# A change to a kernel

A Trainium2 kernel in raw Bass. Each change is traced through the code before it is run; then its result is given, and at the end why.

## The inputs

From the reference program:

~~~python
kernel_name = 'mk_sandwich_d2_jaxref_r8_7dfe58'
~~~

The reference program's inputs, by name, type and shape:

~~~text
L0_attn_hidden_states: float32 [1, 1024, 512]
L0_attn_Wq: float32 [512, 512]
L0_attn_Wk: float32 [128, 512]
L0_attn_Wv: float32 [128, 512]
L0_attn_Wo: float32 [512, 512]
L0_ffn_gate_w: int32 [512, 1792]
L0_ffn_gate_z: int32 [4, 1792]
L0_ffn_gate_s: float32 [4, 1792]
L0_ffn_up_w: int32 [512, 1792]
L0_ffn_up_z: int32 [4, 1792]
L0_ffn_up_s: float32 [4, 1792]
L0_ffn_down_w: int32 [1792, 512]
L0_ffn_down_z: int32 [14, 512]
L0_ffn_down_s: float32 [14, 512]
L1_attn_in_proj_w: float32 [18560, 512]
L1_attn_conv_w: float32 [10240, 1, 4]
L1_attn_conv_b: float32 [10240]
L1_attn_dt_bias: float32 [128]
L1_attn_A_log: float32 [128]
L1_attn_D: float32 [128]
L1_attn_norm_w: float32 [8192]
L1_attn_out_proj_w: float32 [512, 8192]
L1_ffn_W_gate: float32 [1376, 512]
L1_ffn_W_up: float32 [1376, 512]
L1_ffn_W_down: float32 [512, 1376]
~~~

## The kernel

This version passes the check below. Parts that the changes do not touch are left out, as marked.

~~~python
from contextlib import ExitStack
import numpy as np
import concourse.bass as bass
from concourse import mybir
F32 = mybir.dt.float32
# ... lines 6 to 11 stand in the diff
NT = S // P
KD = D // P
HALF = 512
NH, NKV, HD = 32, 8, 16
# ... lines 16 to 23 stand in the diff
GH = MH // MG
CT = GC // P
TAPS = 4
NORMS = 4
def build_program(nc, a, out):
    ctx = ExitStack()
    def sem(name):
        return ctx.enter_context(nc.semaphore(name))
# ... lines 32 to 38 left out
    pA, pB, pC, pD = (psum(n, [P, 2 * HALF]) for n in ("pA", "pB", "pC", "pD"))
    x_res = sb("x_res", [P, NT, D])
    xT = sb("xT", [P, KD, S])
    y_acc = sb("y_acc", [P, NT, D])
    ident = sb("ident", [P, P])
    tri_le = sb("tri_le", [P, P])
    tri_gt = sb("tri_gt", [P, P])
    ones = sb("ones", [P, P])
    stats = sb("stats", [P, NT, 6])
    mean_var = sb("mean_var", [P, NT, 2])
    var_eps = sb("var_eps", [P, NT])
    std = sb("std", [P, NT])
    rstd = sb("rstd", [P, NT])
    with ExitStack() as st:
# ... lines 53 to 77 stand in the diff
        q_gu_z = s_("q_gu_z", [P, 2, 2, KD, P], I32)
        q_gu_s = s_("q_gu_s", [P, 2, 2, KD, P])
        q_d_i = s_("q_d_i", [P, 2, D], I32)
        q_d_z = s_("q_d_z", [P, 2, D], I32)
        q_d_s = s_("q_d_s", [P, 2, D])
        w_gu = s_("w_gu", [P, 2, 2, KD, P])
        w_d = s_("w_d", [P, 2, D])
# ... lines 85 to 87 left out
        s_ = allocator(st)
# ... lines 89 to 121 left out
    x_loaded = sem("x_loaded")
    const_loaded = sem("const_loaded")
    dve_step = sem("dve_step")
    var_ready = sem("var_ready")
    std_ready = sem("std_ready")
# ... lines 127 to 147 stand in the diff
    probsT_ready = sem("probsT_ready")
    heads_ready = sem("heads_ready")
    inv_ready = sem("inv_ready")
    heads_used = sem("heads_used")
    ao_turned = sem("ao_turned")
# ... lines 153 to 156 left out
    def dve_linker(dve):
        count = [0]
        def link(ins):
            count[0] += 1
            ins.then_inc(dve_step, 1)
            dve.wait_ge(dve_step, count[0])
        return link
    def dve_stats(dve, link, src, n):
# ... lines 165 to 170 left out
        nc.vector.tensor_scalar(var_eps[:, :], mean_var[:, :, 1], EPS, None, ALU.add).then_inc(var_ready, 1)
        dve.wait_ge(std_ready, n + 1)
        link(nc.vector.reciprocal(rstd[:, :], std[:, :]))
    def dve_norm_into(dve, link, n_stats, n_norm):
        dve_stats(dve, link, x_res, n_stats)
        for t in range(NT):
            nc.vector.tensor_scalar(y_acc[:, t, :], x_res[:, t, :], mean_var[:, t, 0:1], rstd[:, t:t + 1],
                                    ALU.subtract, ALU.mult).then_inc(xn_ready, 1)
# ... lines 179 to 190 left out
    def pe_turn_x(pe, n):
        for t in range(NT):
# ... lines 193 to 195 left out
            dst = pA[:, (t % 2) * HALF:(t % 2 + 1) * HALF]
# ... lines 197 to 199 left out
    def act_copy_xT(act, n):
        for t in range(NT):
            act.wait_ge(xn_turned, n * NT + t + 1)
            src = pA[:, (t % 2) * HALF:(t % 2 + 1) * HALF].rearrange("p (k c) -> p k c", k=KD)
            nc.scalar.activation(xT[:, :, t * P:(t + 1) * P], src, ACT.Copy).then_inc(xT_ready, 1)
    x_final = sem("x_final")
# ... lines 206 to 232 stand in the diff
        pe.wait_ge(xT_ready, NT)
        for t in range(NT):
            if t >= 2:
                pe.wait_ge(v_copied, t - 1)
            dst = pB[:, (t % 2) * HALF:(t % 2) * HALF + P]
            for k in range(KD):
                last = nc.tensor.matmul(dst, xT[:, k, t * P:(t + 1) * P], w_v[:, k, :],
# ... lines 240 to 305 stand in the diff
            if t >= 2:
                pe.wait_ge(wo_copied, t - 1)
            dst = pB[:, (t % 2) * HALF:(t % 2 + 1) * HALF]
            for k in range(KD):
                last = nc.tensor.matmul(dst, xT[:, k, t * P:(t + 1) * P], w_o[:, k, :],
                                        start=(k == 0), stop=(k == KD - 1))
            last.then_inc(wo_done, 1)
    def attn_act(act):
        act_std(act, 0)
        act_copy_xT(act, 0)
        for t in range(NT):
            act.wait_ge(v_ready, t + 1)
# ... lines 318 to 347 stand in the diff
        for t in range(NT):
            act.wait_ge(ao_turned, t + 1)
            src = pA[:, (t % 2) * HALF:(t % 2 + 1) * HALF].rearrange("p (k c) -> p k c", k=KD)
            nc.scalar.activation(xT[:, :, t * P:(t + 1) * P], src, ACT.Copy).then_inc(ao_ready, 1)
        for t in range(NT):
            act.wait_ge(wo_done, t + 1)
            nc.scalar.activation(y_acc[:, t, :], pB[:, (t % 2) * HALF:(t % 2 + 1) * HALF], ACT.Copy).then_inc(wo_copied, 1)
        act_std(act, 1)
# ... lines 356 to 429 stand in the diff
        names = ("gu_raw_used", "d_raw_used", "gu_ready", "d_ready", "gu_used",
                 "d_used", "gate_ready", "silu_ready", "up_ready", "h_ready", "down_ready", "added", "dq_step")
        sems = {s: sem(f"{name}_{s}") for s in names}
        for s in ("gu_loaded", "d_loaded"):
            sems[s] = [sem(f"{name}_{s}_{p}") for p in ("even", "odd")]
        return dict(sems, nf=nf, quant=quant, gu=w_gu_src, d=w_d_src, norm=norm, pairs=(nf - 1) // 2)
    def ffn_steps(eng, f, step, first, tail):
# ... lines 437 to 440 left out
        for it in range(2 * f["pairs"] + 1, f["nf"]):
            tail(it, it % 2, it // 2)
    def ffn_loads(sp, f):
        gu_free = f["gu_raw_used"] if f["quant"] else f["gu_used"]
        d_free = f["d_raw_used"] if f["quant"] else f["d_used"]
        def load(it, par, nth):
# ... lines 447 to 458 left out
            if f["quant"]:
                sp.dma_start(q_d_i[:, par], f["d"][bass.ds(it, 1)].rearrange("a p n -> (a p) n"))\
                    .then_inc(f["d_loaded"][par], 16)
                sp.dma_start(q_d_z[:, par], a["d_z"][bass.ds(it, 1)].to_broadcast([P, D])).then_inc(f["d_loaded"][par], 16)
                sp.dma_start(q_d_s[:, par], a["d_s"][bass.ds(it, 1)].to_broadcast([P, D])).then_inc(f["d_loaded"][par], 16)
# ... lines 464 to 467 left out
    def ffn_pe(pe, f):
# ... lines 469 to 483 left out
        def down(it, par, nth):
# ... lines 485 to 489 left out
            for t in range(NT):
                pe.wait_ge(f["added"], it * NT + t + 1)
                ps = (pC, pD)[t // 2 % 2][:, (t % 2) * HALF:(t % 2 + 1) * HALF]
                nc.tensor.matmul(ps, ff_h[:, par, t * P:(t + 1) * P], w_d[:, par, :], start=True, stop=True)\
                    .then_inc(f["down_ready"], 1)
        def step(it, par, nth):
            gate_up(it, par, nth)
            down(it - 1, 1 - par, nth - 1 + par)
        ffn_steps(pe, f, step, lambda: gate_up(0, 0, 0), step)
        down(f["nf"] - 1, (f["nf"] - 1) % 2, (f["nf"] - 1) // 2)
    def ffn_act(act, f):
        act_copy_xT(act, f["norm"])
        credit(act, f["silu_ready"], 1)
        def silu(it, par, nth):
            act.wait_ge(f["gate_ready"], it + 1)
            act.wait_ge(f["h_ready"], it + 1)
            nc.scalar.activation(ff_gate[:, :], pA[:, :], ACT.Silu).then_inc(f["silu_ready"], 1)
        ffn_steps(act, f, silu, lambda: silu(0, 0, 0), silu)
    def ffn_dve(dve, f, link):
# ... lines 509 to 517 left out
        def unpack_gu(it, par, nth):
            if f["quant"]:
# ... lines 520 to 527 left out
                dve.sem_inc(f["gu_raw_used"], 1)
# ... lines 529 to 544 left out
        def add_down(it, par):
            for t in range(NT):
                dve.wait_ge(f["down_ready"], it * NT + t + 1)
                ps = (pC, pD)[t // 2 % 2][:, (t % 2) * HALF:(t % 2 + 1) * HALF]
# ... lines 549 to 556 left out
        def step(it, par, nth):
            hidden(it, par)
            unpack_gu(it + 1, 1 - par, nth + par)
            add_down(it - 1, 1 - par)
            unpack_d(it + 1, 1 - par, nth + par)
# ... lines 562 to 570 left out
    NC = CT + 2
# ... lines 572 to 589 left out
        for dst, src in ((w_dt[:, :, :], "w_dt"), (dt_bias[:, :], "dt_bias"), (a_neg[:, :], "a_log"),
                         (d_skip[:, :], "d_skip")):
# ... lines 592 to 608 left out
    def mamba_pe(pe):
# ... lines 610 to 618 left out
        for ps, tri in ((pB, tri_le), (pC, tri_gt), (pD, ones)):
# ... lines 620 to 626 left out
        with pe.Fori(0, MG) as g:
# ... lines 628 to 636 left out
            def turn_hs(c):
                ps = (pB, pC)[c % 2]
# ... lines 639 to 675 left out
            for z in range(NT):
# ... lines 677 to 700 left out
                for j in range(NQ):
# ... lines 702 to 706 left out
                    ps = pA[:, 0:HALF] if j % 2 else pD[:, HALF:2 * HALF]
# ... lines 708 to 731 left out
    def mamba_act(act):
# ... lines 733 to 742 left out
        for dst, ps in ((e_start, pB), (e_end, pC), (e_chunk, pD)):
# ... lines 744 to 753 left out
        with act.Fori(0, MG) as g:
# ... lines 755 to 768 left out
            for c in range(NC):
# ... lines 770 to 774 left out
                dst = conv_out[:, c % 2, :] if c < CT else (bT, cT)[c - CT][:, :]
# ... lines 776 to 793 left out
            for z in range(NT):
# ... lines 795 to 806 left out
                for j in range(NQ):
# ... lines 808 to 810 left out
                    ps = pA[:, 0:HALF] if j % 2 else pD[:, HALF:2 * HALF]
# ... lines 812 to 852 left out
    def mamba_dve(dve, link):
# ... lines 854 to 882 left out
        with dve.Fori(0, MG) as g:
            dve.wait_ge(m["conv_w_loaded"], 16 * (g + 1))
            for c in range(NC):
# ... lines 886 to 891 left out
                own = (g * NC + c) * (TAPS - 1)
                nc.vector.tensor_scalar(o, conv_in[:, c % 2, TAPS - 1:TAPS - 1 + S], w_conv[:, c, TAPS - 1:TAPS],
                                        w_conv[:, c, TAPS:TAPS + 1], ALU.mult, ALU.add).then_inc(m["conv_step"], 1)
                for k in range(TAPS - 2, -1, -1):
                    dve.wait_ge(m["conv_step"], own + TAPS - 1 - k)
                    ins = nc.vector.scalar_tensor_tensor(out=o, in0=conv_in[:, c % 2, k:k + S],
# ... lines 898 to 906 left out
            def variance(z):
                dve.wait_ge(m["sq_ready"], g * NT + z + 1)
                nc.vector.tensor_scalar(ssq[:, :], ssq[:, :], 1.0 / GC, EPS, ALU.mult, ALU.add).then_inc(m["v_ready"], 1)
# ... lines 910 to 917 left out
            for z in range(NT):
# ... lines 919 to 923 left out
                for j in range(NQ):
                    n = (g * NT + z) * NQ + j + 1
                    dve.wait_ge(m["decay_ready"], n + 2)
                    nc.vector.tensor_tensor(decay[:, j % 2], decay[:, j % 2],
                                            cb[:, :].rearrange("p (a l) -> p a l", a=1).to_broadcast([P, QH, P]),
                                            ALU.mult).then_inc(m["mix_ready"], 1)
                steps = (g * NT + z) * 3
                if z:
                    dve.wait_ge(m["y_off_raw"], g * (NT - 1) + z)
                    if z == NT - 1:
                        dve.sem_inc(m["bc_used"], 1)
                    nc.vector.tensor_tensor(by_head(y_off[:, :]), by_head(pC[:, :]), bcast(heads(e_start, z, g), MP),
                                            ALU.mult).then_inc(m["y_off_read"], 1)
# ... lines 937 to 939 left out
                nc.vector.tensor_tensor(y_tok[:, :], pB[:, :], y_tok[:, :], ALU.add).then_inc(m["y_read"], 1)
                dve.wait_ge(m["y_read"], g * NT + z + 2)
                if z:
                    nc.vector.tensor_tensor(y_tok[:, :], y_tok[:, :], y_off[:, :], ALU.add).then_inc(m["y_step"], 1)
                    dve.wait_ge(m["y_step"], g * (NT - 1) * 2 + 2 * z - 1)
                dve.wait_ge(m["gate_silu"], g * NT + z + 2)
                nc.vector.tensor_tensor(y_tok[:, :], y_tok[:, :], gate_s[:, :], ALU.mult).then_inc(m["g_ready"], 1)
                if z:
                    add_out(z - 1)
                if z < NT - 1:
                    if z:
                        nc.vector.tensor_tensor(by_head(state[:, :]), by_head(state[:, :]),
                                                bcast(heads(e_chunk, z, g), MP), ALU.mult).then_inc(m["y_step"], 1)
                        dve.wait_ge(m["y_step"], g * (NT - 1) * 2 + 2 * z)
                        dve.wait_ge(m["state_raw"], g * (NT - 1) + z + 1)
                        nc.vector.tensor_tensor(state[:, :], pC[:, :], state[:, :], ALU.add).then_inc(m["state_ready"], 1)
                    else:
                        dve.wait_ge(m["state_raw"], g * (NT - 1) + z + 1)
                        nc.vector.tensor_copy(state[:, :], pC[:, :]).then_inc(m["state_ready"], 1)
                else:
                    dve.sem_inc(m["y_step"], 1)
            variance(NT - 1)
            add_out(NT - 1)
            dve.sem_inc(m["out_w_used"], 1)
        dve.wait_ge(m["out_added"], MG * NT + 1)
    @block.sync
    def _(sp):
# ... lines 967 to 976 left out
    def _(pe):
# ... lines 978 to 982 left out
    def _(act):
# ... lines 984 to 993 left out
    def _(pool):
# ... lines 995 to 997 left out
    def _(dve):
        link = dve_linker(dve)
# ... lines 1000 to 1009 left out
        dve.sem_inc(x_final, 1)
    ctx.close()
def rope_constants():
    inv = (1.0 / np.float32(10000.0) ** (np.arange(0, HD, 2, dtype=np.float32) / HD)).astype(np.float32)
    freqs = np.outer(np.arange(S, dtype=np.float32), inv).astype(np.float32)
    emb = np.concatenate([freqs, freqs], axis=-1)
    sign = np.where(np.arange(HD) < HD // 2, -1.0, 1.0).astype(np.float32)
    cos, sin = np.zeros((2, P, S), np.float32)
    for h in range(REP):
# ... lines 1019 to 1024 stand in the diff
    cos, sin = rope_constants()
    r = np.arange(P)
    arrays = {
        "x": x.reshape(NT, P, D).transpose(1, 0, 2),
# ... lines 1029 to 1035 stand in the diff
    w_qk = np.zeros((NKV, P, 4, KD, P), np.float32)
    q = wq.T.reshape(D, NKV, REP, HD)
    k = wk.T.reshape(D, NKV, HD)
    for g in range(NKV):
        for h in range(REP):
            c = slice(2 * HD * h, 2 * HD * h + HD)
            for m, w in enumerate((q[:, g, h], q[:, g, h][:, half], k[:, g], k[:, g][:, half])):
# ... lines 1043 to 1093 left out
~~~

## The check

Each version is built for the chip and then run in the instruction-level simulator with its race detector on. The run must end, and the outputs must be finite and agree with the reference within bounds. A version can fail by a data race, a semaphore race, a deadlock, NaN or inf, wrong values, a read of memory that it has not written, or a refusal by the build. The simulator fills memory that was never written with NaN and refuses most reads of bytes that still belong to an earlier tile. The race detector takes semaphore waits and drains, with what follows from them, as order. Queue order serves between TensorE's matmuls and transposes, except in the row-tile case below; on another engine it does not order a compute instruction's write after an earlier compute instruction's read, whatever the distance. It also counts as data races, when nothing orders them, two engines on one PSUM bank and 32-partition quadrant, reads included; two matmuls from different row tiles of one tiling mode into one bank and quadrant; and two Pool instructions in which different Q7 cores both read or both write the same 16 partitions, the cores being counted from each operand's start partition. A wait on an engine's compute instruction covers its earlier compute instructions. Most reads of SBUF or PSUM bytes last written under another tensor's name are refused, padding included.

## Change 1, to the kernel above

~~~diff
--- before.py
+++ after.py
@@ -6,6 +6,8 @@
 I32 = mybir.dt.int32
 ALU = mybir.AluOpType
 ACT = mybir.ActivationFunctionType
+AX = mybir.AxisListType
+BF16 = mybir.dt.bfloat16
 P = 128
 S = 1024
 D = 512
@@ -16,8 +18,20 @@
 REP = NH // NKV
 TOPK = 128
 ROUNDS = TOPK // 8
+UNITS = NT * REP
+SELECTING = UNITS - REP
+TILE_ORDER = [0, 7, 5, 2, 1, 6, 4, 3]
+BATCHES = ((4, 20, 15), (20, 32, 29))
+FLAG_B_AT = 17
+SEARCH = 5
+AIM = 124.5
+SAMPLE = 256
+PICK_STEPS = 92
+FORCE = 0
+KEYS = [(TILE_ORDER[u // REP] + 1) * P for u in range(UNITS)]
+SC_AT = [sum(KEYS[:u]) for u in range(UNITS)]
 EPS = 1e-5
-LOW = -3.0e38
+LOW = -1.0e30
 MH, MP, MN, MG = 128, 64, 128, 8
 INTER = MH * MP
 GC = INTER // MG
@@ -53,25 +67,36 @@
         s_ = allocator(st)
         cosT = s_("cosT", [P, S])
         sinT = s_("sinT", [P, S])
-        w_qk = s_("w_qk", [P, 2, 4, KD, P])
+        w_qk = s_("w_qk", [P, 4, KD, P])
         w_v = s_("w_v", [P, KD, P])
         w_o = s_("w_o", [P, KD, D])
         qT = s_("qT", [P, S])
         kT = s_("kT", [P, S])
-        rope_a = s_("rope_a", [P, S])
-        rope_b = s_("rope_b", [P, S])
         v_all = s_("v_all", [P, NT, NKV, HD + 1])
         v_grp = s_("v_grp", [P, NT, HD + 1])
-        sc = s_("sc", [P, 2, S])
-        work = s_("work", [P, S])
-        keep = s_("keep", [P, S])
+        sc = s_("sc", [P, sum(KEYS)])
+        zb = s_("zb", [P, 3, S])
+        kb = s_("kb", [P, 2, S])
+        junk = s_("junk", [P, 2, S], BF16)
         ex = s_("ex", [P, 2, S])
         pT = s_("pT", [P, 2, NT, P])
+        ident_h = s_("ident_h", [P, P], BF16)
+        future_h = s_("future_h", [P, P], BF16)
+        tabs = s_("tabs", [P, 5, SELECTING])
+        st6 = s_("st6", [P, SELECTING, 6])
+        mean, sd, slope, neg_thr, thr, tmp = (s_(n, [P, SELECTING])
+                                              for n in ("mean", "sd", "slope", "neg_thr", "thr", "tmp"))
+        cur, lo, hi, gap = (s_(n, [P, SELECTING, 2]) for n in ("cur", "lo", "hi", "gap"))
+        m_up, m_down = (s_(n, [P, SELECTING], I32) for n in ("m_up", "m_down"))
+        cand = s_("cand", [P, SELECTING, 9])
+        hot, hot2 = (s_(n, [P, SELECTING, 8]) for n in ("hot", "hot2"))
+        iota8 = s_("iota8", [P, 8])
+        good_sum = s_("good_sum", [P, 2])
+        good_n = s_("good_n", [1, 1], I32)
         top8 = s_("top8", [P, 8])
-        row_max8 = s_("row_max8", [P, 8])
-        neg_max = s_("neg_max", [P, 2])
+        row_max = s_("row_max", [P, UNITS])
+        neg_max = s_("neg_max", [P, UNITS])
         inv_sum = s_("inv_sum", [P, REP])
-        attn_o = s_("attn_o", [P, NT, D])
     with ExitStack() as st:
         s_ = allocator(st)
         q_gu_i = s_("q_gu_i", [P, 2, 2, KD, P], I32)
@@ -127,21 +152,15 @@
     xn_ready = sem("xn_ready")
     xn_turned = sem("xn_turned")
     xT_ready = sem("xT_ready")
-    blk_done = sem("blk_done")
-    wqk_loaded = [sem("wqk_loaded_even"), sem("wqk_loaded_odd")]
+    masks_ready = sem("masks_ready")
+    wqk_loaded = sem("wqk_loaded")
     qk_used = sem("qk_used")
     v_ready = sem("v_ready")
     v_copied = sem("v_copied")
     rope_q = sem("rope_q")
     rope_used = sem("rope_used")
-    rope_own = sem("rope_own")
     qkT_ready = sem("qkT_ready")
     scores_ready = sem("scores_ready")
-    scores_copied = sem("scores_copied")
-    causal_done = sem("causal_done")
-    max_ready = sem("max_ready")
-    sel_step = sem("sel_step")
-    sel_done = sem("sel_done")
     exp_ready = sem("exp_ready")
     probs_ready = sem("probs_ready")
     probs_turned = sem("probs_turned")
@@ -206,27 +225,51 @@
     x_stored = sem("x_stored")
     def credit(eng, s, n):
         eng.sem_inc(s, n)
+    CONSTS = 9 * 16
+    wait_carried = [sem("wait_carried_dve"), sem("wait_carried_pool")]
     def apart(eng):
-        eng.sem_inc(wait_carried[eng is pool_engine], 1)
-    CONSTS = 8 * 16
-    wait_carried = [sem("wait_carried_dve"), sem("wait_carried_pool")]
-    pool_engine = nc.gpsimd
-    UNITS = NT * REP
-    SELECTING = (NT - 1) * REP
-    PER_SEL = 2 * ROUNDS
+        eng.sem_inc(wait_carried[eng is nc.gpsimd], 1)
+    scores_used = sem("scores_used")
+    neg_max_ready = sem("neg_max_ready")
+    var_ln = [sem("var_known_a"), sem("var_known_b")]
+    sd_ready = [sem("sd_ready_a"), sem("sd_ready_b")]
+    sd_step = sem("sd_step")
+    thr_ready = [sem("thr_ready_a"), sem("thr_ready_b")]
+    act_counted = sem("act_counted")
+    dve_counted = sem("dve_counted")
+    pick_step = sem("pick_step")
+    below_masked = sem("below_masked")
+    below_ready = sem("below_ready")
+    good_summed = sem("good_summed")
+    good_total = sem("good_total")
+    good_read = sem("good_read")
+    strike_step = sem("strike_step")
+    chosen = sem("chosen")
+    keep_ready = sem("keep_ready")
+    def unit(u):
+        return TILE_ORDER[u // REP], u % REP
+    def keys(u):
+        return (unit(u)[0] + 1) * P
+    def scores_of(u):
+        return sc[:, SC_AT[u]:SC_AT[u] + keys(u)]
+    N_ACT = [mid - lo for lo, _, mid in BATCHES]
+    N_DVE = [hi - mid for _, hi, mid in BATCHES]
+    def counts_before(n, b, i):
+        return i * sum(n) + (n[0] if b else 0)
+    def batch_of(u):
+        return 0 if u < BATCHES[1][0] else 1
     def attn_loads(sp):
         sp.dma_start(x_res[:, :, :], a["x"]).then_inc(x_loaded, 16)
         for dst, src in ((ident, "ident"), (tri_le, "tri_le"), (tri_gt, "tri_gt"), (ones, "ones"),
                          (cosT, "cosT"), (sinT, "sinT")):
             sp.dma_start(dst[:, :], a[src]).then_inc(const_loaded, 16)
+        sp.dma_start(tabs[:, :, :], a["tabs"]).then_inc(const_loaded, 16)
         sp.dma_start(w_v[:, :, :], a["w_v"]).then_inc(const_loaded, 16)
         sp.dma_start(w_o[:, :, :], a["w_o"]).then_inc(const_loaded, 16)
-        with sp.Fori(0, NKV // 2) as j:
-            for par in range(2):
-                g = 2 * j + par
-                sp.wait_ge(qk_used, g + 1)
-                sp.dma_start(w_qk[:, par], a["w_qk"][bass.ds(g, 1)].rearrange("a p m k c -> (a p) m k c"))\
-                    .then_inc(wqk_loaded[par], 16)
+        with sp.Fori(0, NKV) as g:
+            sp.wait_ge(qk_used, g + 1)
+            sp.dma_start(w_qk[:, :], a["w_qk"][bass.ds(g, 1)].rearrange("a p m k c -> (a p) m k c"))\
+                .then_inc(wqk_loaded, 16)
     def attn_pe(pe):
         pe.wait_ge(const_loaded, CONSTS)
         pe_turn_x(pe, 0)
@@ -240,66 +283,78 @@
                                         start=(k == 0), stop=(k == KD - 1))
             last.then_inc(v_ready, 1)
         pe.wait_ge(v_copied, NT)
-        with pe.Fori(0, NKV // 2) as j:
-            for par in range(2):
-                g = 2 * j + par
-                pe.wait_ge(wqk_loaded[par], 16 * (j + 1))
-                for m in range(4):
-                    ps = (pA, pB)[m % 2]
-                    if m < 2:
-                        pe.wait_ge(scores_copied, g * UNITS + 1)
-                    else:
-                        pe.wait_ge(rope_used, 4 * g + m - 1)
-                    for half in range(2):
-                        for k in range(KD):
-                            last = nc.tensor.matmul(ps[:, half * HALF:(half + 1) * HALF], w_qk[:, par, m, k, :],
-                                                    xT[:, k, half * HALF:(half + 1) * HALF],
-                                                    start=(k == 0), stop=(k == KD - 1))
-                    last.then_inc(rope_q, 1)
-                def scores(u):
-                    t, h = divmod(u, REP)
-                    if u < 2:
-                        pe.wait_ge(rope_used, 4 * g + 3 + u)
-                    else:
-                        pe.wait_ge(scores_copied, g * UNITS + u)
-                    ps = (pA, pB)[u % 2]
-                    n = (t + 1) * P
-                    for c in range(0, n, HALF):
-                        e = min(n, c + HALF)
-                        last = nc.tensor.matmul(ps[:, c:e], qT[HD * 2 * h:HD * 2 * (h + 1), t * P:(t + 1) * P],
-                                                kT[HD * 2 * h:HD * 2 * (h + 1), c:e], start=True, stop=True)
-                    last.then_inc(scores_ready, 1)
-                def weigh(u):
-                    t, h = divmod(u, REP)
-                    pe.wait_ge(probsT_ready, g * UNITS + u + 1)
-                    if h == 0:
-                        pe.wait_ge(heads_used, g * NT + t + 1)
-                    for k in range(t + 1):
-                        last = nc.tensor.matmul(pD[:, h * (HD + 1):(h + 1) * (HD + 1)], pT[:, u % 2, k, :],
-                                                v_grp[:, k, :], start=(k == 0), stop=(k == t))
-                    last.then_inc(heads_ready, 1)
-                pe.wait_ge(qkT_ready, 2 * g + 2)
-                scores(0)
-                for u in range(UNITS):
-                    t, h = divmod(u, REP)
-                    if u + 1 < UNITS:
-                        scores(u + 1)
-                    pe.wait_ge(probs_ready, g * UNITS + u + 1)
-                    if u >= 1:
-                        pe.wait_ge(probsT_ready, g * UNITS + u)
-                    for k in range(t + 1):
-                        last = nc.tensor.transpose(pC[:, k * P:(k + 1) * P], ex[:, u % 2, k * P:(k + 1) * P], ident[:, :])
-                    last.then_inc(probs_turned, 1)
-                    if u >= 1:
-                        weigh(u - 1)
-                weigh(UNITS - 1)
-        pe.wait_ge(heads_used, NKV * NT + 1)
+        with pe.Fori(0, NKV) as g:
+            pe.wait_ge(wqk_loaded, 16 * (g + 1))
+            pe.wait_ge(good_read, 2 * g + 1)
+            for m in range(4):
+                ps = (pA, pB)[m % 2]
+                if m < 2:
+                    pe.wait_ge(scores_used, g * UNITS + 2)
+                else:
+                    pe.wait_ge(rope_used, 4 * g + m - 1)
+                for half in range(2):
+                    for k in range(KD):
+                        last = nc.tensor.matmul(ps[:, half * HALF:(half + 1) * HALF], w_qk[:, m, k, :],
+                                                xT[:, k, half * HALF:(half + 1) * HALF],
+                                                start=(k == 0), stop=(k == KD - 1))
+                last.then_inc(rope_q, 1)
+            pe.wait_ge(qkT_ready, 2 * g + 2)
+            pe.wait_ge(masks_ready, 2)
+            for u in range(UNITS):
+                t, h = unit(u)
+                if u < 2:
+                    pe.wait_ge(rope_used, 4 * g + 3 + u)
+                else:
+                    pe.wait_ge(scores_used, g * UNITS + u + 1)
+                ps = (pA, pB)[u % 2]
+                n = keys(u)
+                for c in range(0, n, HALF):
+                    e = min(n, c + HALF)
+                    nc.tensor.matmul(ps[:, c:e], qT[HD * 2 * h:HD * 2 * (h + 1), t * P:(t + 1) * P],
+                                     kT[HD * 2 * h:HD * 2 * (h + 1), c:e], start=True, stop=(e < n))
+                nc.tensor.matmul(ps[:, n - P:n], ident_h[:, :], future_h[:, :], start=False, stop=True)\
+                    .then_inc(scores_ready, 1)
+            def flag(b):
+                pe.wait_ge(good_summed, 2 * g + b + 1)
+                pe.wait_ge(good_read, 2 * g + b + 1)
+                nc.tensor.matmul(pA[0:1, 0:1], good_sum[:, b:b + 1], ones[:, 0:1], start=True, stop=True)\
+                    .then_inc(good_total, 1)
+            def turn(u):
+                if u < REP:
+                    pe.wait_ge(exp_ready, g * UNITS + UNITS + u + 1)
+                else:
+                    pe.wait_ge(probs_ready, g * SELECTING + u - REP + 3)
+                pe.wait_ge(probsT_ready, g * UNITS + u + 1)
+                for k in range(keys(u) // P):
+                    last = nc.tensor.transpose(pC[:, k * P:(k + 1) * P], ex[:, u % 2, k * P:(k + 1) * P], ident[:, :])
+                last.then_inc(probs_turned, 1)
+            def weigh(u):
+                j, h = divmod(u, REP)
+                nk = keys(u) // P
+                pe.wait_ge(probsT_ready, g * UNITS + u + 2)
+                if h == 0:
+                    pe.wait_ge(heads_used, g * NT + j + 1)
+                at = (j % 2) * HALF + h * (HD + 1)
+                for k in range(nk):
+                    last = nc.tensor.matmul(pD[:, at:at + HD + 1], pT[:, u % 2, k, :],
+                                            v_grp[:, k, :], start=(k == 0), stop=(k == nk - 1))
+                last.then_inc(heads_ready, 1)
+            for u in range(UNITS):
+                if u == BATCHES[0][0]:
+                    flag(0)
+                if u == FLAG_B_AT:
+                    flag(1)
+                turn(u)
+                if u >= 1:
+                    weigh(u - 1)
+            weigh(UNITS - 1)
+        pe.wait_ge(heads_used, NKV * NT + 2)
         for t in range(NT):
             if t >= 2:
                 pe.wait_ge(ao_ready, t - 1)
             dst = pA[:, (t % 2) * HALF:(t % 2 + 1) * HALF]
             for k in range(KD):
-                last = nc.tensor.transpose(dst[:, k * P:(k + 1) * P], attn_o[:, t, k * P:(k + 1) * P], ident[:, :])
+                last = nc.tensor.transpose(dst[:, k * P:(k + 1) * P], y_acc[:, t, k * P:(k + 1) * P], ident[:, :])
             last.then_inc(ao_turned, 1)
         for t in range(NT):
             pe.wait_ge(ao_ready, t + 1)
@@ -318,30 +373,51 @@
             nc.scalar.activation(v_all[:, t, :, 0:HD],
                                  pB[:, (t % 2) * HALF:(t % 2) * HALF + P].rearrange("p (g d) -> p g d", g=NKV),
                                  ACT.Copy).then_inc(v_copied, 1)
-        credit(act, scores_copied, 1)
+        credit(act, exp_ready, UNITS)
+        credit(act, act_counted, 2)
+        credit(act, probsT_ready, 1)
         with act.Fori(0, NKV) as g:
-            def copy_scores(u):
-                n = (u // REP + 1) * P
-                act.wait_ge(scores_ready, g * UNITS + u + 1)
-                act.wait_ge(sel_done, g * UNITS + u + 1)
-                nc.scalar.activation(sc[:, u % 2, 0:n], (pA, pB)[u % 2][:, 0:n], ACT.Copy).then_inc(scores_copied, 1)
+            def deviation(b):
+                lo, hi, _ = BATCHES[b]
+                s = slice(lo - REP, hi - REP)
+                act.wait_ge(var_ln[b], g + 1)
+                nc.scalar.activation(sd[:, s], sd[:, s], ACT.Ln).then_inc(sd_step, 1)
+                act.wait_ge(sd_step, 2 * g + b + 1)
+                nc.scalar.activation(sd[:, s], sd[:, s], ACT.Exp, scale=0.5).then_inc(sd_ready[b], 1)
+            def count(b, i):
+                lo, _, mid = BATCHES[b]
+                act.wait_ge(thr_ready[b], g * SEARCH + i + 1)
+                done = g * SEARCH * sum(N_ACT) + counts_before(N_ACT, b, i)
+                for u in range(lo, mid):
+                    act.wait_ge(act_counted, done + u - lo + 1)
+                    nc.scalar.activation(junk[:, (u - lo + counts_before(N_ACT, b, i)) % 2, 0:keys(u)], scores_of(u),
+                                         ACT.Sign, bias=neg_thr[:, u - REP:u - REP + 1],
+                                         accum_out=cur[:, u - REP, 1:2]).then_inc(act_counted, 1)
+            def exponentials(u):
+                if u < REP:
+                    act.wait_ge(neg_max_ready, g + 1)
+                elif u == BATCHES[0][0] or u == BATCHES[1][0]:
+                    act.wait_ge(chosen, 2 * g + batch_of(u) + 1)
+                if u >= 2:
+                    act.wait_ge(probs_turned, g * UNITS + u - 1)
+                nc.scalar.activation(ex[:, u % 2, 0:keys(u)], scores_of(u), ACT.Exp, bias=neg_max[:, u:u + 1],
+                                     scale=1.0 / float(np.sqrt(HD))).then_inc(exp_ready, 1)
             def copy_probs(u):
                 act.wait_ge(probs_turned, g * UNITS + u + 1)
                 if u >= 2:
                     act.wait_ge(heads_ready, g * UNITS + u - 1)
-                n = u // REP + 1
-                nc.scalar.activation(pT[:, u % 2, 0:n, :], pC[:, 0:n * P].rearrange("p (n c) -> p n c", c=P),
+                n = keys(u)
+                nc.scalar.activation(pT[:, u % 2, 0:n // P, :], pC[:, 0:n].rearrange("p (n c) -> p n c", c=P),
                                      ACT.Copy).then_inc(probsT_ready, 1)
-            copy_scores(0)
+            deviation(0)
+            count(0, 0)
+            deviation(1)
+            count(1, 0)
+            for i in range(1, SEARCH):
+                count(0, i)
+                count(1, i)
             for u in range(UNITS):
-                n = (u // REP + 1) * P
-                if u + 1 < UNITS:
-                    copy_scores(u + 1)
-                act.wait_ge(max_ready, g * UNITS + u + 1)
-                if u >= 2:
-                    act.wait_ge(probs_turned, g * UNITS + u - 1)
-                nc.scalar.activation(ex[:, u % 2, 0:n], sc[:, u % 2, 0:n], ACT.Exp, bias=neg_max[:, u % 2:u % 2 + 1],
-                                     scale=1.0 / float(np.sqrt(HD))).then_inc(exp_ready, 1)
+                exponentials(u)
                 if u >= 1:
                     copy_probs(u - 1)
             copy_probs(UNITS - 1)
@@ -356,74 +432,249 @@
         act_std(act, 2)
     def attn_pool(pool):
         with pool.Fori(0, NKV) as g:
-            for u in range(UNITS):
-                t = u // REP
-                pool.wait_ge(scores_copied, g * UNITS + u + 2)
-                apart(pool)
-                diag = sc[:, u % 2, t * P:(t + 1) * P]
-                nc.gpsimd.affine_select(out=diag, in_=diag, compare_op=ALU.is_ge, fill=LOW, base=0,
-                                        pattern=[[-1, P]], channel_multiplier=1).then_inc(causal_done, 1)
+            def lower(u):
+                z = zb[:, (u - REP) % 3, 0:keys(u)]
+                pool.wait_ge(below_masked, g * SELECTING + u - REP + 1)
+                nc.gpsimd.tensor_tensor(z, scores_of(u), z, ALU.add).then_inc(below_ready, 1)
+            def drop(u):
+                e = ex[:, u % 2, 0:keys(u)]
+                pool.wait_ge(keep_ready, g * SELECTING + u - REP + 1)
+                pool.wait_ge(exp_ready, g * UNITS + UNITS + u + 1)
+                nc.gpsimd.tensor_tensor(e, e, kb[:, u % 2, 0:keys(u)], ALU.mult).then_inc(probs_ready, 1)
+            (a0, a1, _), (b0, b1, _) = BATCHES
+            for u in range(a0, a1):
+                lower(u)
+            for i in range(a1 - a0):
+                if b0 + i < b1:
+                    lower(b0 + i)
+                drop(a0 + i)
+            for u in range(b0, b1):
+                drop(u)
     def attn_dve(dve, link):
         link(nc.vector.memset(v_all[:, :, :, HD:HD + 1], 1.0))
         dve.wait_ge(x_loaded, 16)
         dve_norm_into(dve, link, 0, 0)
         dve.wait_ge(v_copied, NT)
         dve.wait_ge(const_loaded, CONSTS)
-        credit(dve, heads_used, 1)
-        credit(dve, qk_used, 2)
-        credit(dve, sel_done, 2)
+        nc.vector.tensor_copy(ident_h[:, :], ident[:, :]).then_inc(masks_ready, 1)
+        link(nc.vector.tensor_tensor(zb[:, 0, 0:P], tri_le[:, :], ident[:, :], ALU.subtract))
+        nc.vector.tensor_scalar(future_h[:, :], zb[:, 0, 0:P], LOW, None, ALU.mult).then_inc(masks_ready, 1)
+        for k in range(8):
+            link(nc.vector.memset(iota8[:, k:k + 1], float(k)))
+        credit(dve, heads_used, 2)
+        credit(dve, dve_counted, 3)
+        credit(dve, qk_used, 1)
+        credit(dve, scores_used, 2)
+        credit(dve, good_read, 1)
+        credit(dve, probs_ready, 2)
+        zt, it, inv_n, half_n, n_seen = (tabs[:, i, :] for i in range(5))
         with dve.Fori(0, NKV) as g:
+            steps = [0]
+            def step(ins):
+                steps[0] += 1
+                ins.then_inc(pick_step, 1)
+                dve.wait_ge(pick_step, g * PICK_STEPS + steps[0])
             nc.vector.tensor_copy(v_grp[:, :, :], v_all[:, :, bass.ds(g, 1), :].rearrange("p t a d -> p (t a) d"))
             for m, dst in ((0, qT), (1, kT)):
                 dve.wait_ge(rope_q, 4 * g + 2 * m + 1)
-                nc.vector.tensor_tensor(rope_a[:, :], pA[:, :], cosT[:, :], ALU.mult).then_inc(rope_used, 1)
+                nc.vector.tensor_tensor(zb[:, 0, :], pA[:, :], cosT[:, :], ALU.mult).then_inc(rope_used, 1)
                 dve.wait_ge(rope_q, 4 * g + 2 * m + 2)
-                nc.vector.tensor_tensor(rope_b[:, :], pB[:, :], sinT[:, :], ALU.mult).then_inc(rope_used, 1)
+                nc.vector.tensor_tensor(zb[:, 1, :], pB[:, :], sinT[:, :], ALU.mult).then_inc(rope_used, 1)
                 dve.wait_ge(rope_used, 4 * g + 2 * m + 2)
-                nc.vector.tensor_tensor(dst[:, :], rope_a[:, :], rope_b[:, :], ALU.add).then_inc(qkT_ready, 1)
+                nc.vector.tensor_tensor(dst[:, :], zb[:, 0, :], zb[:, 1, :], ALU.add).then_inc(qkT_ready, 1)
                 dve.wait_ge(qkT_ready, 2 * g + m + 1)
             dve.sem_inc(qk_used, 1)
-            def finish_tile(t):
-                dve.wait_ge(heads_ready, g * UNITS + t * REP + REP)
-                o = pD[:, 0:REP * (HD + 1)].rearrange("p (h d) -> p h d", h=REP)
+            def take(u):
+                dve.wait_ge(scores_ready, g * UNITS + u + 1)
+                dve.wait_ge(exp_ready, g * UNITS + u + 1)
+                nc.vector.tensor_scalar(scores_of(u), (pA, pB)[u % 2][:, 0:keys(u)], 1.0, None, ALU.mult, ALU.max,
+                                        accum_out=row_max[:, u:u + 1]).then_inc(scores_used, 1)
+            def sample(u):
+                dve.wait_ge(scores_used, g * UNITS + u + 3)
+                return nc.vector.bn_stats(st6[:, u - REP, :], scores_of(u)[:, 0:min(SAMPLE, keys(u) - P)])
+            def variance(b):
+                lo, hi, _ = BATCHES[b]
+                s = slice(lo - REP, hi - REP)
+                nc.vector.tensor_tensor(mean[:, s], st6[:, s, 1], st6[:, s, 4], ALU.add)
+                step(nc.vector.tensor_tensor(sd[:, s], st6[:, s, 2], st6[:, s, 5], ALU.add))
+                nc.vector.tensor_scalar(mean[:, s], mean[:, s], 0.5, None, ALU.mult)
+                nc.vector.scalar_tensor_tensor(out=sd[:, s], in0=sd[:, s], scalar=1e-20, in1=inv_n[:, s],
+                                               op0=ALU.max, op1=ALU.mult).then_inc(var_ln[b], 1)
+            def first_thresholds(b):
+                lo_, hi_, _ = BATCHES[b]
+                s = slice(lo_ - REP, hi_ - REP)
+                dve.wait_ge(sd_ready[b], g + 1)
+                nc.vector.tensor_tensor(slope[:, s], it[:, s], sd[:, s], ALU.mult)
+                step(nc.vector.tensor_tensor(tmp[:, s], zt[:, s], sd[:, s], ALU.mult))
+                step(nc.vector.tensor_tensor(cur[:, s, 0], tmp[:, s], mean[:, s], ALU.add))
+                nc.vector.tensor_scalar(neg_thr[:, s], cur[:, s, 0], -1.0, None, ALU.mult).then_inc(thr_ready[b], 1)
+                nc.vector.scalar_tensor_tensor(out=lo[:, s, 0], in0=sd[:, s], scalar=-6.0, in1=mean[:, s],
+                                               op0=ALU.mult, op1=ALU.add)
+                nc.vector.scalar_tensor_tensor(out=hi[:, s, 0], in0=sd[:, s], scalar=6.0, in1=mean[:, s],
+                                               op0=ALU.mult, op1=ALU.add)
+                nc.vector.tensor_copy(lo[:, s, 1], n_seen[:, s])
+                step(nc.vector.memset(hi[:, s, 1], 0.0))
+            def count(b, i):
+                _, hi_, mid = BATCHES[b]
+                before = counts_before(N_DVE, b, i)
+                done = g * SEARCH * sum(N_DVE) + before
+                for u in range(mid, hi_):
+                    dve.wait_ge(dve_counted, done + u - mid + 1)
+                    nc.vector.tensor_scalar(zb[:, (before + u - mid) % 3, 0:keys(u)], scores_of(u),
+                                            cur[:, u - REP, 0:1], None, ALU.is_ge, ALU.add,
+                                            accum_out=cur[:, u - REP, 1:2]).then_inc(dve_counted, 1)
+            def narrow(b, i):
+                lo_, hi_, mid = BATCHES[b]
+                s, s_act = slice(lo_ - REP, hi_ - REP), slice(lo_ - REP, mid - REP)
+                pair = [P, hi_ - lo_, 2]
+                wide = lambda mask: mask[:, s].rearrange("p (u a) -> p u a", a=1).to_broadcast(pair)
+                dve.wait_ge(act_counted, g * SEARCH * sum(N_ACT) + counts_before(N_ACT, b, i) + N_ACT[b] + 2)
+                dve.wait_ge(dve_counted, g * SEARCH * sum(N_DVE) + counts_before(N_DVE, b, i) + N_DVE[b] + 3)
+                step(nc.vector.scalar_tensor_tensor(out=cur[:, s_act, 1], in0=cur[:, s_act, 1], scalar=0.5,
+                                                    in1=half_n[:, s_act], op0=ALU.mult, op1=ALU.add))
+                nc.vector.tensor_scalar(m_up[:, s], cur[:, s, 1], AIM, None, ALU.is_ge)
+                step(nc.vector.tensor_scalar(m_down[:, s], cur[:, s, 1], AIM, None, ALU.is_lt))
+                apart(dve)
+                nc.vector.copy_predicated(lo[:, s, :], wide(m_up), cur[:, s, :])
+                step(nc.vector.copy_predicated(hi[:, s, :], wide(m_down), cur[:, s, :]))
+                if i == 0:
+                    step(nc.vector.scalar_tensor_tensor(out=tmp[:, s], in0=cur[:, s, 1], scalar=AIM, in1=slope[:, s],
+                                                        op0=ALU.subtract, op1=ALU.mult))
+                    step(nc.vector.tensor_tensor(cur[:, s, 0], cur[:, s, 0], tmp[:, s], ALU.add))
+                elif i < SEARCH - 1:
+                    step(nc.vector.tensor_tensor(gap[:, s, :], hi[:, s, :], lo[:, s, :], ALU.subtract))
+                    step(nc.vector.reciprocal(tmp[:, s], gap[:, s, 1]))
+                    step(nc.vector.scalar_tensor_tensor(out=tmp[:, s], in0=lo[:, s, 1], scalar=AIM, in1=tmp[:, s],
+                                                        op0=ALU.subtract, op1=ALU.mult))
+                    step(nc.vector.tensor_tensor(tmp[:, s], tmp[:, s], gap[:, s, 0], ALU.mult))
+                    step(nc.vector.tensor_tensor(cur[:, s, 0], lo[:, s, 0], tmp[:, s], ALU.subtract))
+                else:
+                    nc.vector.tensor_copy(cur[:, s, :], hi[:, s, :])
+                    step(nc.vector.tensor_scalar(m_up[:, s], lo[:, s, 1], TOPK + 0.25, None, ALU.is_lt))
+                    apart(dve)
+                    step(nc.vector.copy_predicated(cur[:, s, :], wide(m_up), lo[:, s, :]))
+                    step(nc.vector.tensor_copy(cand[:, s, 0], cur[:, s, 0]))
+                if i < SEARCH - 1:
+                    nc.vector.tensor_scalar(neg_thr[:, s], cur[:, s, 0], -1.0, None, ALU.mult)\
+                        .then_inc(thr_ready[b], 1)
+            def mask_below(u):
+                nc.vector.tensor_scalar(zb[:, (u - REP) % 3, 0:keys(u)], scores_of(u), cur[:, u - REP, 0:1], LOW,
+                                        ALU.is_ge, ALU.mult).then_inc(below_masked, 1)
+            def best_below(u):
+                dve.wait_ge(below_ready, g * SELECTING + u - REP + 1)
+                apart(dve)
+                return nc.vector.max(cand[:, u - REP, 1:9], zb[:, (u - REP) % 3, 0:keys(u)])
+            def strike_out(b):
+                lo_, hi_, _ = BATCHES[b]
+                for u in range(lo_, hi_):
+                    s_u, w_u, m_u = scores_of(u), zb[:, 0, 0:keys(u)], zb[:, 1, 0:keys(u)]
+                    nc.vector.max(top8[:, :], s_u).then_inc(strike_step, 1)
+                    dve.wait_ge(strike_step, 1)
+                    nc.vector.match_replace(w_u, top8[:, :], s_u, LOW).then_inc(strike_step, 1)
+                    with dve.Fori(1, ROUNDS) as r:
+                        dve.wait_ge(strike_step, 2 * r)
+                        apart(dve)
+                        nc.vector.max(top8[:, :], w_u).then_inc(strike_step, 1)
+                        dve.wait_ge(strike_step, 2 * r + 1)
+                        apart(dve)
+                        nc.vector.match_replace(w_u, top8[:, :], w_u, LOW).then_inc(strike_step, 1)
+                    dve.wait_ge(strike_step, 2 * ROUNDS)
+                    nc.vector.tensor_tensor(m_u, s_u, w_u, ALU.is_equal).then_inc(strike_step, 1)
+                    dve.wait_ge(strike_step, 2 * ROUNDS + 1)
+                    nc.vector.memset(thr[:, u - REP:u - REP + 1], LOW / 8)
+                    nc.vector.scalar_tensor_tensor(out=s_u, in0=m_u, scalar=LOW, in1=s_u, op0=ALU.mult, op1=ALU.add)\
+                        .then_inc(strike_step, 1)
+                    dve.wait_ge(strike_step, 2 * ROUNDS + 2)
+                    dve.sem_clear(strike_step)
+            def choose(b):
+                lo_, hi_, _ = BATCHES[b]
+                n = hi_ - lo_
+                s = slice(lo_ - REP, hi_ - REP)
+                wide = lambda x: x[:, s].rearrange("p (u a) -> p u a", a=1).to_broadcast([P, n, 8])
+                eight = iota8[:, :].rearrange("p (a k) -> p a k", a=1).to_broadcast([P, n, 8])
+                step(nc.vector.tensor_scalar(tmp[:, s], cur[:, s, 1], -1.0, float(TOPK), ALU.mult, ALU.add))
+                step(nc.vector.tensor_tensor(hot[:, s, :], eight, wide(tmp), ALU.is_equal))
+                nc.vector.tensor_tensor(hot2[:, s, :], hot[:, s, :], cand[:, s, 1:9], ALU.mult)
+                step(nc.vector.tensor_tensor(hot[:, s, :], hot[:, s, :], cand[:, s, 0:8], ALU.mult))
+                nc.vector.tensor_reduce(tmp[:, s], hot2[:, s, :], AX.X, ALU.add)
+                step(nc.vector.tensor_reduce(thr[:, s], hot[:, s, :], AX.X, ALU.add))
+                step(nc.vector.tensor_tensor(tmp[:, s], tmp[:, s], thr[:, s], ALU.is_lt))
+                nc.vector.tensor_reduce(good_sum[:, b:b + 1], tmp[:, s], AX.X, ALU.add).then_inc(good_summed, 1)
+                dve.wait_ge(good_total, 2 * g + b + 1)
+                nc.vector.tensor_copy(good_n[0:1, 0:1], pA[0:1, 0:1]).then_inc(good_read, 1)
+                dve.wait_ge(good_read, 2 * g + b + 2)
+                apart(dve)
+                found = nc.vector.value_load(good_n[0:1, 0:1], min_val=0, max_val=P * n)
+                with dve.If(found < P * n - FORCE):
+                    strike_out(b)
+                dve.sem_inc(chosen, 1)
+            def keep(u):
+                dve.wait_ge(probs_ready, g * SELECTING + u - REP + 1)
+                nc.vector.tensor_scalar(kb[:, u % 2, 0:keys(u)], scores_of(u), thr[:, u - REP:u - REP + 1], None,
+                                        ALU.is_ge).then_inc(keep_ready, 1)
+            def finish_tile(j):
+                t = TILE_ORDER[j]
+                dve.wait_ge(heads_ready, g * UNITS + j * REP + REP)
+                at = (j % 2) * HALF
+                o = pD[:, at:at + REP * (HD + 1)].rearrange("p (h d) -> p h d", h=REP)
                 nc.vector.reciprocal(inv_sum[:, :], o[:, :, HD]).then_inc(inv_ready, 1)
-                dve.wait_ge(inv_ready, g * NT + t + 1)
-                dst = attn_o[:, t, bass.ds(g * (REP * HD), REP * HD)].rearrange("p (h d) -> p h d", h=REP)
+                dve.wait_ge(inv_ready, g * NT + j + 1)
+                dst = y_acc[:, t, bass.ds(g * (REP * HD), REP * HD)].rearrange("p (h d) -> p h d", h=REP)
                 nc.vector.tensor_tensor(dst, o[:, :, 0:HD],
                                         inv_sum[:, :].rearrange("p (h a) -> p h a", a=1).to_broadcast([P, REP, HD]),
                                         ALU.mult).then_inc(heads_used, 1)
-            for u in range(UNITS):
-                t, h = divmod(u, REP)
-                n = (t + 1) * P
-                s_u, w_u, e_u = sc[:, u % 2, 0:n], work[:, 0:n], ex[:, u % 2, 0:n]
-                dve.wait_ge(causal_done, g * UNITS + u + 1)
-                own = g * (SELECTING * PER_SEL + REP) + (REP + (u - REP) * PER_SEL if t else u)
-                apart(dve)
-                nc.vector.max(row_max8[:, :], s_u).then_inc(sel_step, 1)
-                dve.wait_ge(sel_step, own + 1)
-                nc.vector.tensor_scalar(neg_max[:, u % 2:u % 2 + 1], row_max8[:, 0:1],
-                                        -1.0 / float(np.sqrt(HD)), None, ALU.mult).then_inc(max_ready, 1)
-                if t == 0:
-                    dve.wait_ge(exp_ready, g * UNITS + u + 1)
-                    dve.sem_inc(sel_done, 1)
-                    dve.sem_inc(probs_ready, 1)
-                else:
-                    nc.vector.match_replace(w_u, row_max8[:, :], s_u, LOW).then_inc(sel_step, 1)
-                    with dve.Fori(1, ROUNDS) as r:
-                        dve.wait_ge(sel_step, own + 2 * r)
-                        apart(dve)
-                        nc.vector.max(top8[:, :], w_u).then_inc(sel_step, 1)
-                        dve.wait_ge(sel_step, own + 2 * r + 1)
-                        apart(dve)
-                        nc.vector.match_replace(w_u, top8[:, :], w_u, LOW).then_inc(sel_step, 1)
-                    dve.wait_ge(sel_step, own + PER_SEL)
-                    nc.vector.tensor_tensor(keep[:, 0:n], s_u, w_u, ALU.not_equal).then_inc(sel_done, 1)
-                    dve.wait_ge(sel_done, g * UNITS + u + 3)
-                    dve.wait_ge(exp_ready, g * UNITS + u + 1)
-                    nc.vector.tensor_tensor(e_u, e_u, keep[:, 0:n], ALU.mult).then_inc(probs_ready, 1)
-                if h == 1 and t >= 1:
-                    finish_tile(t - 1)
+            (a0, a1, _), (b0, b1, _) = BATCHES
+            for u in range(a0):
+                take(u)
+            for b in range(2):
+                for u in range(*BATCHES[b][:2]):
+                    take(u)
+                    if u > BATCHES[b][0]:
+                        sample(u - 1)
+                step(sample(BATCHES[b][1] - 1))
+                if b:
+                    first_thresholds(0)
+                    count(0, 0)
+                variance(b)
+            nc.vector.tensor_scalar(neg_max[:, :], row_max[:, :], -1.0 / float(np.sqrt(HD)), None, ALU.mult)\
+                .then_inc(neg_max_ready, 1)
+            first_thresholds(1)
+            for i in range(SEARCH):
+                if i:
+                    count(0, i)
+                    narrow(1, i - 1)
+                count(1, i)
+                narrow(0, i)
+            mask_below(a0)
+            mask_below(a0 + 1)
+            narrow(1, SEARCH - 1)
+            for u in range(a0, a1):
+                if u + 2 < a1:
+                    mask_below(u + 2)
+                last = best_below(u)
+            step(last)
+            choose(0)
+            mask_below(b0)
+            mask_below(b0 + 1)
+            for i in range(a1 - a0):
+                u = b0 + i
+                if u < b1:
+                    if u + 2 < b1:
+                        mask_below(u + 2)
+                    last = best_below(u)
+                    if u == b1 - 1:
+                        step(last)
+                keep(a0 + i)
+                if i >= 2 and (i - 2) % REP == 0:
+                    finish_tile((a0 + i) // REP - 1)
+                if i == FLAG_B_AT - a0 - 1:
+                    choose(1)
+            for u in range(b0, b1):
+                keep(u)
+                if (u - 2) % REP == 0:
+                    finish_tile(u // REP - 1)
             finish_tile(NT - 1)
+            assert steps[0] == PICK_STEPS, steps[0]
         dve.wait_ge(wo_copied, NT)
         dve_residual(dve, link, 1)
     def ffn_plan(name, nf, quant, w_gu_src, w_d_src, norm):
@@ -1019,6 +1270,17 @@
         cos[2 * HD * h:2 * HD * h + HD] = np.cos(emb).T
         sin[2 * HD * h:2 * HD * h + HD] = (np.sin(emb) * sign).T
     return cos, sin
+def search_tables():
+    from statistics import NormalDist
+    nd = NormalDist()
+    tabs = np.zeros((P, 5, SELECTING), np.float32)
+    for i in range(SELECTING):
+        t = TILE_ORDER[i // REP + 1]
+        for p in range(P):
+            n = t * P + p + 1
+            z = nd.inv_cdf(1.0 - min(AIM, n - 0.5) / n)
+            tabs[p, :, i] = z, 1.0 / (n * nd.pdf(z)), 1.0 / min(SAMPLE, t * P), (t + 1) * P / 2, n
+    return tabs
 def lay_out(x, wq, wk, wv, wo, gate_w, gate_z, gate_s, up_w, up_z, up_s, down_w, down_z, down_s,
             in_w, conv_w, conv_b, dt_bias, a_log, d_skip, norm_w, out_w, f_gate, f_up, f_down):
     k_tiles = lambda w: w.reshape(KD, P, -1).transpose(1, 0, 2)
@@ -1029,7 +1291,7 @@
         "ident": np.eye(P, dtype=np.float32), "ones": np.ones((P, P), np.float32),
         "tri_le": (r[:, None] <= r[None, :]).astype(np.float32),
         "tri_gt": (r[:, None] > r[None, :]).astype(np.float32),
-        "cosT": cos, "sinT": sin,
+        "cosT": cos, "sinT": sin, "tabs": search_tables(),
         "w_v": k_tiles(wv.T), "w_o": k_tiles(wo.T),
     }
     half = (np.arange(HD) + HD // 2) % HD
~~~

### Trace

1. Hunks, in order.
   - Constants: UNITS 32, SELECTING 28, TILE_ORDER, BATCHES (4..20 and 20..32), LOW now -1e30.
   - Attention buffers: `sc` holds all units, `zb` three slots, `kb`, `junk`, search tables; `attn_o`, `rope_a`/`rope_b`, `work` and `keep` go; `w_qk` becomes single.
   - Semaphores: the `sel_*`, `causal_done` and `scores_copied` sets are replaced.
   - Loads: `tabs` added (CONSTS 9*16); one `w_qk` slot.
   - PE: scores plus a bf16 mask matmul, `flag`, `turn`, `weigh`; `y_acc` replaces `attn_o`.
   - ACT: Ln/Exp deviation, Sign counts, exponentials.
   - Pool: `lower`, `drop`.
   - DVE: take, sample, search, candidate selection, fallback, keep.
   - Host: `search_tables`.

2. Space, in bytes per partition. The printed global tensors come to 49152 + 2048 + 352 = 51552. Attention: tensors up to `v_grp` 39712, `sc` 18432*4 = 73728, `zb` 12288, `kb` 8192, `junk` 4096, `ex` and `pT` 16384, masks 512, `tabs` 560, `st6` 672, six rows 672, pairs 896, `m_*` 224, `cand` 1008, `hot*` 1792, and the small ones 348, which sum to 161084. The total is 212636. The Trainium skill's SBUF page gives about 208 KiB usable, 212992. It fits by 356 bytes; padding each tensor to 32 bytes adds about 228 and still fits. The allocator lines are left out.

3. Does the mask reach the right entries? `tri_le - ident` is 1 for r < c, scaled by LOW; identity times this lands on `ps[:, n-P:n]`, the diagonal block. The preceding score chunk has `start=True` on the same bank and the mask has `start=False`, so it adds. Partition is query, column is key: future keys get -1e30. The score matmul uses 32 rows, the mask all 128, so they are not two row tiles of one mode.

4. `y_acc` now holds both the normalised input and the head outputs. The first `finish_tile` comes after `dve.wait_ge(v_copied, NT)`, which follows every transpose of the input. ACT later overwrites `y_acc` after `wo_done`, whose matmuls follow all the head transposes on PE. Ordered.

5. Semaphore counts, first group. `good_read` starts at 1: `flag(0)` needs 1, DVE raises it to 2, `flag(1)` needs 2, DVE raises it to 3, and group 1 waits for 3. `exp_ready` has 32 credits, so `take(u)` in group 1 needs `exponentials(u)` of group 0. `probs_ready` has 2 credits; `keep(u)` waits for u-3, so `drop(u-2)` is done before `kb[:, u % 2]` is rewritten. `heads_used` has 2 credits for two halves of `pD`. These agree.

6. Steps per group: sample 2, variance 2, first thresholds 6, narrow 2*(15+2+15+3) = 70, `step(last)` 2, choose 10. The sum is 92 = PICK_STEPS.

7. Can the second batch deadlock? `choose(1)` runs at i = 12, after `keep(16)`. PE's `flag(1)` sits before `turn(17)`, after `turn(16)` and `weigh(15)`; `turn(16)` needs `drop(16)`, whose `keep(16)` is already issued. `weigh(12)` needs two finished tiles, and these come at i = 2 and i = 6. ACT's `exponentials(20)` waits for `chosen`, after `copy_probs(18)`; nothing before `flag(1)` needs it. No cycle.

8. Is the search sound? ACT's Sign sum times 0.5 plus keys/2 gives the count. `lo` starts at n >= 129 and `hi` at 0, so the gap in counts stays nonzero. If the missing rank is outside 0..7, `hot` is all zero, `0 < 0` is false, and `found` falls short, so `strike_out` runs. The values look right, fallback included: unselected scores go to about -1e30 and `thr` is LOW/8.

9. DVE reuse of `zb` while counting: the write to slot k waits on `dve_counted` with 3 credits, so the write three earlier is complete. The first use, `future_h` reading `zb[:, 0, 0:P]`, is covered by the following `link(memset)` before rope writes there.

10. Next, `zb` while looking below the threshold. `mask_below(u)` writes slot (u-4)%3, Pool's `lower(u)` rewrites it, and `best_below(u)` reads it with `nc.vector.max(cand..., zb[:, (u - REP) % 3, ...])`. Issue order on DVE:
    - before the loop: mask(4) slot 0, mask(5) slot 1;
    - u = 4: mask(6) slot 2; wait `below_ready` 1; max reads slot 0;
    - u = 5: mask(7) writes slot 0; wait `below_ready` 2; max reads slot 1;
    - u = 6: mask(8) writes slot 1, and so on.
    Does anything order max(4) before mask(7)? The `max` carries no increment inside the loop; only the last gets `step(last)`. `mask_below` contains no wait at all. The wait and `apart` in `best_below` stand before the max, not between it and the next mask.

11. Could an indirect path close it? Before mask(7), the latest wait is `below_ready` for u = 4. Pool reached it after `below_masked` 1, that is after mask(4), earlier than max(4). Nothing returns from max(4). The middle trip u = 12 has the same shape: mask(14) writes slot 1, just read by max(11). The last mask of the batch, mask(19) at u = 17, overwrites slot 0 of max(16). By the check's rule, DVE queue order does not order a write after an earlier read, so this is an unordered pair.

12. Does the second batch differ? There `keep(a0+i)` waits on `probs_ready`, which reaches back through Pool to `keep` two units earlier. At iteration i that covers reads up to about i-3, not the max of i-1 whose slot mask(u+2) overwrites. The gap remains there too.

13. Other DVE write-after-read places: `tmp` and `m_up` follow stepped instructions; `cur` follows waits on `act_counted`; `inv_sum` is ordered through PE's `heads_used`; `top8` waits on `strike_step`. Those close.

14. Weighing. Space, masking, counts and the search hold as printed. The slot rotation in step 10 is on every schedule and in group 0: a DVE read of `zb` and a DVE write to the same slot with no wait between. The forecast is a data race on `zb`. What doubt remains lies in how strictly the detector applies that rule to adjacent DVE instructions.

Verdict before the run: it fails with a data race (chance of passing: 32 in 100).

### Result

The version was refused by the build.

~~~text
AssertionError: ran out of SBUF while allocating tensor inv_sum (dt.float32[128, 4]); need 16B, have 0B (base=229344, top=229344)
  line 1353, in kernel: build_program(nc, aps, out.rearrange("(t p) d -> p t d", p=P))
  line 99, in build_program: inv_sum = s_("inv_sum", [P, REP])
  line 50, in sb: return stack.enter_context(nc.sbuf_tensor(name, shape, dt))
~~~

## Trying a fix

The allocator asks for 16 bytes for `inv_sum` and has 0, since its base has reached the top, 229344. It is the last attention tensor. Step 2's sum, padded, is 212864 bytes, 212832 without `inv_sum`; above 16384 reserved bytes that reaches 229216. The other 128 are not in that sum, and the top lies 32 bytes below 224 KiB. The change widened `row_max` and `neg_max` to 128 bytes each. The repair must supply at least 32 bytes. `neg_max` can be computed in `row_max`: nothing else reads the raw maxima, and `take(u)` of the next group waits for `exponentials(u)` before rewriting that column. The build stopped before step 10's unordered pair could run; by the printed rule it is a fault too, so every `max` in `best_below` gets its step, adding 26 to `PICK_STEPS`.

~~~diff
--- before.py
+++ after.py
@@ -27,5 +27,5 @@
 AIM = 124.5
 SAMPLE = 256
-PICK_STEPS = 92
+PICK_STEPS = 118
 FORCE = 0
 KEYS = [(TILE_ORDER[u // REP] + 1) * P for u in range(UNITS)]
@@ -96,5 +96,4 @@
         top8 = s_("top8", [P, 8])
         row_max = s_("row_max", [P, UNITS])
-        neg_max = s_("neg_max", [P, UNITS])
         inv_sum = s_("inv_sum", [P, REP])
     with ExitStack() as st:
@@ -401,5 +400,5 @@
                 if u >= 2:
                     act.wait_ge(probs_turned, g * UNITS + u - 1)
-                nc.scalar.activation(ex[:, u % 2, 0:keys(u)], scores_of(u), ACT.Exp, bias=neg_max[:, u:u + 1],
+                nc.scalar.activation(ex[:, u % 2, 0:keys(u)], scores_of(u), ACT.Exp, bias=row_max[:, u:u + 1],
                                      scale=1.0 / float(np.sqrt(HD))).then_inc(exp_ready, 1)
             def copy_probs(u):
@@ -637,5 +636,5 @@
                     count(0, 0)
                 variance(b)
-            nc.vector.tensor_scalar(neg_max[:, :], row_max[:, :], -1.0 / float(np.sqrt(HD)), None, ALU.mult)\
+            nc.vector.tensor_scalar(row_max[:, :], row_max[:, :], -1.0 / float(np.sqrt(HD)), None, ALU.mult)\
                 .then_inc(neg_max_ready, 1)
             first_thresholds(1)
@@ -652,6 +651,5 @@
                 if u + 2 < a1:
                     mask_below(u + 2)
-                last = best_below(u)
-            step(last)
+                step(best_below(u))
             choose(0)
             mask_below(b0)
@@ -662,7 +660,5 @@
                     if u + 2 < b1:
                         mask_below(u + 2)
-                    last = best_below(u)
-                    if u == b1 - 1:
-                        step(last)
+                    step(best_below(u))
                 keep(a0 + i)
                 if i >= 2 and (i - 2) % REP == 0:
~~~

Removing `neg_max` frees 128 bytes, and `inv_sum` needs at most 32 with padding. The in-place scaling follows the steps of `variance(1)`, which cover all takes. The 28 maxima now carry 28 steps instead of 2, so 92 becomes 118, and each slot's read is complete before its next mask. No wait is added on another engine, so no cycle arises. The doubt lies in faults of this large rewrite that the refused build has hidden. Chance of passing: 60 in 100.

The patched version passed the check.

The run confirms that the version now builds and passes; it was not run on a chip. The patch cures the space fault and gives up no part of the change, since `neg_max` lives on in `row_max`. No run tested the added steps alone. The 128 bytes remain unexplained, and "at least 32 bytes" rests on guessed padding: the message asks for 16.

## Why change 1 failed

The rule is that the tensors of one allocation scope, together with the global ones, must fit the SBUF that the allocator offers, whatever their lifetimes. Before the change `sc` was `[P, 2, S]`, 8192 bytes; all units take 73728. Dropping `rope_a`, `rope_b`, `work`, `keep`, `attn_o` and half of `w_qk` returns 40960 of the added 65536, and the new search tensors come on top.

On a chip. The build refuses this version, so no program exists and nothing reaches a chip.

The trace in hindsight. Step 2 went wrong. Its sums recount correctly (212636, plus 228 of padding), but "It fits by 356 bytes" and "still fits" took an approximate 208 KiB as an exact limit and the printed tensors as the whole demand, while lines were left out. With padding only 128 bytes were left on that count. The last tensor in the list was the one at risk, and step 14, which repeats that space holds as printed, should have ranked a refusal ahead of any race, since the build comes first.

Steps 10 to 12 named a second fault, the unordered reuse of a `zb` slot by `mask_below(u + 2)` after `max`. The refused build could not show it, and the patched version orders each of these reads before the next mask, so its pass does not settle whether the check would have reported the pair.

Step 13 reaches a right conclusion for `inv_sum` by a wrong path. `heads_used` starts with two credits, so the PE's wait for tile j covers only `finish_tile(j - 2)` and earlier. The read of `inv_sum` in `finish_tile(j - 1)` is ordered before the next write by a later `keep`, through `keep_ready`, `probs_ready` and `heads_ready`.

To carry over. When a change enlarges SBUF tensors until the padded sum is within a few hundred bytes of an approximate capacity, treat the margin as unproven until the allocator's limit and every tensor are counted, and weigh a build refusal before any runtime fault.
